# A change to a kernel

A Trainium2 kernel in raw Bass. Each change is traced through the code before it is run; then its result is given, and at the end why.

## The inputs

From the reference program:

~~~python
kernel_name = 'mk_prb_d1_jaxref_r8_8b0793'
~~~

The reference program's inputs, by name, type and shape:

~~~text
L0_attn_x: float32 [8, 512, 128]
L0_attn_Wq_down: float32 [128, 1024]
L0_attn_Wk_down: float32 [128, 1024]
L0_attn_Wv_down: float32 [128, 1024]
L0_attn_Wq_up_c: float32 [64, 4]
L0_attn_Wq_up_e: float32 [64, 4]
L0_attn_Wk_up_c: float32 [64, 4]
L0_attn_Wk_up_e: float32 [64, 4]
L0_attn_Wv_up: float32 [64, 8]
L0_attn_Wc: float32 [128, 128]
L0_ffn_Wqkv: float32 [6, 128, 3072]
L0_ffn_q_scale: float32 [6, 64]
L0_ffn_k_scale: float32 [6, 64]
L0_ffn_Wo: float32 [6, 1024, 128]
L0_ffn_ln_g: float32 [6, 128]
L0_ffn_ln_b: float32 [6, 128]
L0_ffn_W1: float32 [6, 128, 682]
L0_ffn_b1: float32 [6, 682]
L0_ffn_W2: float32 [6, 341, 128]
L0_ffn_b2: float32 [6, 128]
~~~

## The kernel

This version passes the check below. Parts that the changes do not touch are left out, as marked.

~~~python
import math
from contextlib import ExitStack
import numpy as np
import concourse.bass as bass
from concourse import mybir
F32, F32R, BF16 = mybir.dt.float32, mybir.dt.float32r, mybir.dt.bfloat16
ACT = mybir.ActivationFunctionType
ALU = mybir.AluOpType
AX = mybir.AxisListType
P = 128
B, T, C = 8, 512, 128
TT = T // P
NTOK = B * T
HEADS, DA, LAT = 16, 8, 64
DEPTH, D, WIN = 6, 64, 32
# ... lines 16 to 23 left out
def shape_constants():
# ... lines 25 to 27 left out
    t = np.arange(T, dtype=f32)
    freqs = (t[:, None] * inv_freq[None, :]).astype(f32)
    freqs = np.concatenate([freqs, freqs], -1)
    base = ((half + f32(0.4 * D)) / f32(1.4 * D)).astype(f32)
    power = ((t - T // 2) / (WIN // 2)).astype(f32)
    scale = (base[None, :] ** power[:, None]).astype(f32)
# ... lines 34 to 40 left out
    rot = rot.reshape(TT, P, 2, 2, D).transpose(1, 0, 2, 3, 4).astype(f32)
# ... lines 42 to 45 left out
    ca = np.concatenate([np.ones((T, 4), f32), np.cos(fr)], -1)
    sa = np.concatenate([np.zeros((T, 4), f32), np.sin(fr) * s4], -1)
    ca, sa = np.tile(ca, (1, HEADS)).T, np.tile(sa, (1, HEADS)).T
    qs = f32(1.0 / math.sqrt(DA))
    crot = np.stack([ca * qs, sa * qs, ca, sa], 1).astype(f32)
    row, key = np.arange(P), np.arange(2 * WIN)
    q = row % WIN
    ok = (key[None] >= q[:, None]) & (key[None] <= q[:, None] + WIN)
    first = ok & (key[None] >= WIN)
# ... lines 55 to 66 left out
def build(nc, ins, out, layers=DEPTH):
    ctx = ExitStack()
    with ctx:
# ... lines 70 to 73 left out
        scratch = nc.dram_tensor("x_plus_causal", [B, TT, P, C], F32, kind="Internal").ap()
        xd = ins["x"].rearrange("b (t p) c -> b p t c", p=P)
        qk_rows = nc.dram_tensor("qk_rows", [2, 2, P, 4, T], F32R, kind="Internal").ap().bitcast(F32)
# ... lines 77 to 79 left out
        xT = sb("xT", [NTOK])
        ident = sb("ident", [P])
        identb = sb("identb", [P], BF16)
        lmask = sb("lmask", [2, HP * 2 * WIN], BF16)
# ... lines 84 to 94 left out
        rot = sb("rot", [TT, 2, 2, D])
        rots = sb("rots", [TT, 2, 2, D])
        qks = sb("qks", [2, 2, D])
        xs = sb("xs", [WIN + T])
        xwin = sb("xwin", [TT, 2, 4, P], F32R)
        p2 = sb("p2", [2, HP, 2, 2 * WIN], F32R)
# ... lines 101 to 104 left out
        at = [0]
# ... lines 106 to 113 left out
        ysb = take(2, 8, HEADS * WIN)
# ... lines 115 to 117 left out
        xw = take(TT, 2, C)
        qbd = take(2, HP, 4, 2, WIN)
        kT = take(HP, WIN + T)
        assert at[0] <= AREA
        at[0] = 0
# ... lines 123 to 126 left out
        ld, lrs = take(B, T), take(B, T)
        at[0] = at_ln
        gg = take(2, 3, 512)
        uu = take(2, 3, 512)
        assert at[0] <= AREA - 4096 - HP * (WIN + T)
        at[0] = 0
        et0, et1, et2 = take(2, 4, T), take(2, 4, T - P), take(2, 4, T - P)
        v32 = take(2, TT * 4 * 2, 2, 32)
        crot = take(4, T)
        ra, rb_ = take(2, T), take(2, T)
        ysum, yraw, yT = take(T), take(T), take(2, T)
# ... lines 138 to 143 left out
        xres = take(2, TT, C)
        assert at[0] <= AREA
        xb = ysum
        wd = area[:, NTOK:NTOK + 3 * HP * P].rearrange("p (a b c) -> p a b c", a=3, b=HP)
        xtok = area[:, 0:NTOK].rearrange("p (n c) -> p n c", c=C)
        lx = xn_all.rearrange("p (b t) -> p b t", t=T)
        final = area[:, AREA - 2 * NTOK:AREA].rearrange("p (s b t c) -> p s b t c", s=2, b=B, t=TT)
        lnm, lnv, lnr = sb("lnm", [NTOK // P]), sb("lnv", [NTOK // P]), sb("lnr", [NTOK // P])
        mlp = p2[:, :, :, :, :].rearrange("p a b c d -> p (a b c d)").rearrange("p (s e t) -> p s e t", s=2, e=2)
        mlp_hi, mlp_lo = mlp[:, 0], mlp[:, 1]
        split_qk = mlp
        stacks = xwin[:, :, :, :, :].rearrange("p a b c d -> p (a b c d)").rearrange("p (s g t) -> p s g t", s=2, g=4)
        qm = xwin[:, :, :, :, :].rearrange("p a b c d -> p (a b c d)").rearrange("p (n x t) -> p n x t", n=4, x=2)
        stack_q = wqk_hi[:, :].rearrange("p (g t) -> p g t", g=4)
        stack_k = wqk_lo[:, :].rearrange("p (g t) -> p g t", g=4)
        mrows = ptT[:, :, 0:2, :]
        xs_hi, xs_lo = xwin[:, :, 0, 0, :], xwin[:, :, 1, 0, :]
        chunks = [stacks[:, i // 4, i % 4, :] for i in range(8)]
        chunks += [ptT[:, i // 2, 4 * (i % 2):4 * (i % 2) + 4, :].rearrange("p a b -> p (a b)") for i in range(4)]
        uu_hi = [chunks[0:3], chunks[3:6]]
        uu_lo = [chunks[6:9], chunks[9:12]]
        spare = sb("spare", [28])
        banks = ctx.enter_context(nc.psum_tensor("bank", [P, 8, 512], F32))
        ps = [banks[:, i, :] for i in range(8)]
        pj, rbank, sbank, tbank, ybank, mbank = ps[0:2], ps[2], ps[3], ps[4], ps[5:7], ps[7]
        S = {n: sem(n) for n in (
            "const", "xload0", "xload1", "xload2", "xload3", "c_weights", "eps_set", "wo_zero", "w_loaded", "w_loaded2", "w1_loaded", "w2_loaded",
            "wcomb_mm", "wcomb_ready",
            "ln0_mean", "ln0_sq", "ln0_rstd", "ln0_x", "xn_tr", "xT_ready", "xs_zero",
            "rows_set", "rows_out0", "rows_out1", "qk_out", "mx_out", "v32_zero", "v32_set", "nmx_zero", "c_proj", "c_half", "c_rope", "c_split",
            "stack_q0", "stack_q1", "stack_q2", "stack_q3", "stack_k0", "stack_k1", "stack_k2", "stack_k3", "qm_ready", "v_mm", "v_half",
            "rows_read", "rows_read_act", "c_s1", "c_mt", "c_mh", "mrow0", "mrow1", "mrow2", "mrow3",
            "c_s2", "c_exp", "c_sel", "c_pv", "c_perm", "c_inv", "c_yraw", "yT_ready", "ca_mm", "res_in", "ca_out",
            "kT_zero", "w_split", "w_split_h", "w_split_a", "rots_ready", "wvo_mm", "wvo_ready", "xs_part", "xs_high", "xs_ready",
            "proj", "sq", "rotd", "ssq", "ssq_raw", "guard_set", "ln_part", "rn", "add", "qn", "tr", "ev", "score",
            "smax", "sub", "masked", "exp", "ssum", "srec", "pn", "pt", "ptev", "yy", "yev",
            "xwt", "xwev", "oo", "xupd",
            "lx", "lx_zero", "lmean", "ldif", "lsq", "lvar", "lln", "lrs", "xn", "bias", "b1_ready", "mhi", "mlo", "gate", "gelu", "aa",
            "uu", "uh", "ul", "w2_split", "down", "mx",
            "f_in", "f_tr", "f_sum", "f_out",
        )}
        block = ctx.enter_context(nc.Block())
        def pipeline(eng, step):
            for t in range(LAG):
                step(t, 0, 0)
            with eng.Fori(0, B - 2) as i:
                for t in range(LAG, LAG + TT):
                    step(t, i, 1)
            for t in range(LAG, LAG + 2 * TT):
                step(t, B - 2, 2)
        def behind(t, i, part, lag):
            s = t - lag
            if (part == 0 and s < 0) or (part == 2 and s >= 2 * TT):
                return None
            return s % TT, i + s // TT
        SLOTS = B * 4
        FIRST, LAST = -7, 4 * (B - 1) + 9
        def valid(a):
            return 0 <= a < B
        def slot(n):
            return 0 <= n < SLOTS
        by_act = ("v", "perm")
        turn, ordinal, count = {}, {}, {"rows_read": 0, "rows_read_act": 0}
        order = []
# ... lines 208 to 231 left out
        def _(sp):
# ... lines 233 to 288 left out
            for l in range(layers + 1):
# ... lines 290 to 293 left out
                sp.wait_ge(S["w_split"], l * 8)
                sp.wait_ge(S["wvo_mm"], l * 4)
# ... lines 296 to 299 left out
                sp.dma_start(qks[:, :, :, :], ins["qks"][source].unsqueeze(0).to_broadcast([P, 2, 2, D])).then_inc(S["w_loaded"], 16)
                if l == layers:
                    break
                sp.wait_ge(S["mx"], l * B)
# ... lines 304 to 318 left out
        def _(pe):
# ... lines 320 to 326 left out
            for b in range(B):
# ... lines 328 to 337 left out
                for t in range(TT):
                    m = nc.tensor.transpose(ps[b % 4][:, t * P:(t + 1) * P], xtok[:, b * TT + t, :], ident[:, :])
# ... lines 340 to 347 left out
            def project_causal(a, side):
                o = free_banks("rope", a, side)
                for i in range(2):
                    mm(o[:, i, :], wcomb[:, 2 * side + i, :], xT[:, a * T:(a + 1) * T]).then_inc(S["c_proj"], 1)
            def causal_values(a):
                o = free_banks("v", a)
                for t in range(TT):
                    m = mm(o[:, 0, t * P:(t + 1) * P], xT[:, a * T + t * P:a * T + (t + 1) * P], wcomb[:, 4, :])
# ... lines 356 to 364 left out
            def causal_out(a):
                o = free_banks("out", a)
                pe.wait_ge(S["yT_ready"], 2 * a + 2)
                for t in range(TT):
# ... lines 369 to 371 left out
            def rows_of_scores(n, u):
                hg, x, qt = n % 4, u % 2, TT - 1 - u // 2
# ... lines 374 to 385 left out
            def columns_of_scores(n, p):
# ... lines 387 to 393 left out
                for kt, c0 in blocks:
                    for g, rows in ((0, low), (1, high)):
                        m = mm(o[g][:, c0:c0 + T - kt * P], stack_k[rows, hg, kt * P:(kt + 1) * P], qm[rows, n % 4, x, kt * P:T],
                               c0 == 0, True)
                        if kt == blocks[-1][0]:
                            m.then_inc(S["c_s2"], 1)
            def weigh_causal(n):
# ... lines 401 to 405 left out
                for kt in range(TT):
                    pe.wait_ge(S["c_sel"], 4 * n + kt + 1)
                    e, c0 = ((et0, 0), (et1, 0), (et2, 0), (et2, 2 * P))[kt]
                    for r in range(4):
                        m = mm(ps[7][32 * r:32 * r + 32, kt * P:T], v32[:, a % 2, (kt * 4 + r) * 2 + hg // 2, hg % 2, :],
                               e[:, n % 2, r, c0:c0 + T - kt * P], hg % 2 == 0 and kt == 0, hg % 2 == 1 and kt == 3)
# ... lines 412 to 451 left out
            with pe.Fori(0, layers) as l:
# ... lines 453 to 463 left out
                def step(t, i, part):
                    def g_of(bt):
                        return l * B + bt
                    def join_weights():
                        if part or t >= 4:
                            return
                        if t == 0:
                            pe.wait_ge(S["wo_zero"], 1)
                            pe.wait_ge(S["mx"], l * B)
                        pe.wait_ge(S["w_loaded"], (l + 1) * (5 * 16))
                        pe.wait_ge(S["wvo_ready"], 4 * l + t)
# ... lines 475 to 478 left out
                        m.then_inc(S["wvo_mm"], 1)
                    def project(c):
                        if not (v := behind(t, i, part, 0)):
                            return
                        tt, bt = v
                        if c == 0:
                            pe.wait_ge(S["xs_ready"], g_of(bt) * 4 + tt + 1)
                        if part == 0 and t == 0:
                            pe.wait_ge(S["w_split"], 8 * l + 2 * c + 2)
                        g = g_of(bt) * 16 + (4 * tt + c)
# ... lines 489 to 491 left out
                        split3(pj[c % 2][:, :], xs_hi[:, tt, :], xs_lo[:, tt, :], wqk_hi[:, w], wqk_lo[:, w])\
                            .then_inc(S["proj"], 1)
                    def turn_qk(c):
                        if not (v := behind(t, i, part, 1)):
                            return
                        tt, bt = v
                        g = g_of(bt) * 16 + (4 * tt + c)
                        pe.wait_ge(S["qn"], g + 7)
                        if c == 3:
                            pe.wait_ge(S["xwev"], g_of(bt) * 4 + tt + 1)
# ... lines 502 to 507 left out
                    def score(wp):
                        if not (v := behind(t, i, part, 2)):
                            return
                        tt, bt = v
                        pe.wait_ge(S["ev"], g_of(bt) * 16 + 4 * tt + 4)
                        if part == 0 and t == 2 and wp == 0:
                            pe.wait_ge(S["sub"], g_of(bt) * 8)
                            mm(sbank[:, :], identb[:, :], lmask[:, 0, :], True, False)
                        else:
                            pe.wait_ge(S["masked"], g_of(bt) * 8 + 2 * tt + wp)
                        for g in range(HP):
                            for x in range(2):
                                hp, w = 2 * (g // 2) + x, wp + 2 * (g % 2)
                                k0 = tt * P + w * WIN
                                m = mm(sbank[64 * x:64 * x + 64, g * 64:(g + 1) * 64],
                                       qbd[:, tt % 2, hp, w, :, :].rearrange("p a b -> p (a b)"),
                                       kT[:, hp, k0:k0 + 2 * WIN], False, x == 1 and g == HP - 1)
                        m.then_inc(S["score"], 1)
                    def turn_p(wp):
                        if not (v := behind(t, i, part, 3)):
                            return
                        tt, bt = v
                        m_ = g_of(bt) * 8 + 2 * tt + wp
# ... lines 531 to 536 left out
                    def weigh(lag, wp):
                        if not (v := behind(t, i, part, lag)):
                            return
                        tt, bt = v
                        m_ = g_of(bt) * 8 + 2 * tt + wp
                        pe.wait_ge(S["ptev"], m_ + 1)
                        pe.wait_ge(S["xwev"], g_of(bt) * 4 + tt + 1)
# ... lines 544 to 551 left out
                    def windows():
                        if not (v := behind(t, i, part, 1)):
                            return
                        tt, bt = v
                        g = g_of(bt) * 4 + tt
                        pe.wait_ge(S["ev"], g * 4 + 3)
                        for wp in range(2):
                            m = nc.tensor.transpose(rbank[:, wp * P:(wp + 1) * P], xs[:, tt * P + wp * WIN:(tt + 1) * P + wp * WIN],
                                                    ident[:, :])
                        m.then_inc(S["xwt"], 1)
                    def project_out(wp):
                        for lag, k in OUT_PARTS[wp]:
                            v = behind(t, i, part, lag)
                            if not v or v[0] % 2 == 0:
                                continue
                            tt, bt = v
                            hf = tt // 2
                            if k == 0:
                                pe.wait_ge(S["yev"], g_of(bt) * 8 + 2 * tt + 2)
                                pe.wait_ge(S["xupd"], g_of(bt) * 2 + hf)
                            for h in range(4 * k, 4 * k + 4):
                                m = mm(mbank[:, 0:256], wvo[:, h, :], ysb[:, hf, :, h * WIN:(h + 1) * WIN],
                                       h == 0, h == HEADS - 1)
                            if k == 3:
                                m.then_inc(S["oo"], 1)
                    if part == 2 and t == LAG + 2 * TT - 1:
                        pe.wait_ge(S["rotd"], (l + 1) * (16 * B) + 1)
                        pe.wait_ge(S["sq"], (l + 1) * (16 * B) + 1)
                        pe.wait_ge(S["ev"], (l + 1) * (16 * B))
                        pe.wait_ge(S["masked"], (l + 1) * (8 * B))
                        for b in range(4):
                            mean(b)
                    for wp in range(2):
# ... lines 585 to 593 stand in the diff
                        project_out(wp)
                    join_weights()
                pipeline(pe, step)
                for b in range(4):
                    if b == 3:
                        pe.wait_ge(S["xupd"], (l + 1) * (2 * B))
                    variance(b)
                    mean(b + 4)
                for b in range(4, B):
                    variance(b)
                pe.wait_ge(S["ldif"], (l + 1) * B)
                pe.wait_ge(S["w1_loaded"], (l + 1) * 16)
                pe.wait_ge(S["w_loaded2"], (l + 1) * (9 * 16))
                for c, (f0, fn) in enumerate(FCH):
                    for j, f in ((c, f0), (3 + c, FF + f0)):
                        m = mm(ps[3][0:fn, j:j + 1], w1[:, f:f + fn], lng[:, 1:2])
                m.then_inc(S["bias"], 1)
                def down(n, e):
                    pe.wait_ge(S["ul"], n * 3 + 3)
                    pe.wait_ge(S["mx"], n - 1 if e else n)
                    for c, (f0, fn) in enumerate(FCH):
                        mm(ps[6 + e][:, :], w2_hi[0:fn, c, :], uu_hi[e][c][0:fn], c == 0, False)
                        mm(ps[6 + e][:, :], w2_hi[0:fn, c, :], uu_lo[e][c][0:fn], False, False)
                        m = mm(ps[6 + e][:, :], w2_lo[0:fn, c, :], uu_hi[e][c][0:fn], False, c == 2)
                    m.then_inc(S["down"], 1)
                def mlp_pair(n0, first):
                    for e in range(2):
# ... lines 621 to 642 left out
                pe.wait_ge(S["w_split_a"], 2 * l + 2)
# ... lines 644 to 649 left out
            for b in range(B):
                pe.wait_ge(S["mx"], (layers - 1) * B + (b + 1 if b < 6 else B))
                for t in range(TT):
                    c0 = b * T + t * P
                    m = nc.tensor.transpose(ps[b][:, t * P:(t + 1) * P], xT[:, c0:c0 + P], ident[:, :])
                m.then_inc(S["f_tr"], 1)
        @block.scalar
        def _(act):
# ... lines 658 to 661 left out
            def turned_tokens(b):
                act.wait_ge(S["xn_tr"], b + 1)
                copy(xT[:, b * T:(b + 1) * T], ps[b % 4][:, :]).then_inc(S["xT_ready"], 1)
# ... lines 665 to 691 left out
            for side in range(2):
                copy(split_qk[:, side, 0, :], krows[:, side:side + 1].to_broadcast([P, T])).then_inc(S["rows_set"], 1)
            def exp_pair(n, p):
# ... lines 695 to 697 left out
                w = T if T_ == 0 else T - P
# ... lines 699 to 753 left out
            def heads_of_weights(l):
                act.wait_ge(S["w_loaded"], (l + 1) * (5 * 16))
                for c in range(4):
                    w = slice(c * 512, (c + 1) * 512)
                    copy(wqk_hi[:, w], wqk_raw[:, w]).then_inc(S["w_split_h"], 1)
# ... lines 759 to 761 left out
            with act.Fori(0, layers) as l:
                def heads_of_tokens(tt, bt):
                    g = (l * B + bt) * 4 + tt
                    act.wait_ge(S["xs_part"], g + 1)
                    c0 = WIN + tt * P
                    copy(xs_hi[:, tt, :], xs[:, c0:c0 + P]).then_inc(S["xs_high"], 1)
# ... lines 768 to 771 left out
                def step(t, i, part):
                    def g_of(bt):
                        return l * B + bt
                    def joined_weights():
                        if part or t >= 4:
                            return
                        act.wait_ge(S["wvo_mm"], 4 * l + t + 1)
                        copy(wvo[:, 4 * t:4 * t + 4, :], mbank[:, :].rearrange("p (a b) -> p a b", a=4))\
                            .then_inc(S["wvo_ready"], 1)
                    def square(c):
                        if not (v := behind(t, i, part, 0)):
                            return
                        tt, bt = v
                        g = g_of(bt) * 16 + (4 * tt + c)
                        act.wait_ge(S["proj"], g + 1)
                        act.wait_ge(S["ssq_raw"], g + 1 - c % 2)
                        nc.scalar.activation(sqb[:, c, :], pj[c % 2][:, :], ACT.Square).then_inc(S["sq"], 1)
                    def norms(lag, half):
                        if not (v := behind(t, i, part, lag)):
                            return
                        tt, bt = v
                        n = (g_of(bt) * 4 + tt) * 2 + half
# ... lines 794 to 800 left out
                        act.wait_ge(S["qn"], (g_of(bt) * 16 + 4 * tt + 2 * half))
                        nc.scalar.activation(rn[:, tt % 2, half, :], lnb[:, tt % 2, half, :], ACT.Exp, scale=-0.5)\
                            .then_inc(S["rn"], 1)
                    def turned_qk(c):
                        if not (v := behind(t, i, part, 1)):
                            return
                        tt, bt = v
                        act.wait_ge(S["tr"], g_of(bt) * 16 + (4 * tt + c) + 4)
                        if part == 0 and t == 1:
                            act.wait_ge(S["kT_zero"], 1)
                        if c == 0:
                            act.wait_ge(S["score"], (g_of(bt) * 4 + tt) * 2)
# ... lines 813 to 817 left out
                        else:
                            m = copy(kT[:, 4 * (c - 2):4 * (c - 2) + 4, WIN + tt * P:WIN + (tt + 1) * P],
                                     rbank[:, :].rearrange("p (j q) -> p j q", j=4))
                        m.then_inc(S["ev"], 1)
                    def exp(lag, wp):
                        if not (v := behind(t, i, part, lag)):
                            return
                        tt, bt = v
                        act.wait_ge(S["sub"], g_of(bt) * 8 + 2 * tt + wp + 1)
                        nc.scalar.activation(dd[:, wp, :], dd[:, wp, :], ACT.Exp).then_inc(S["exp"], 1)
                    def mask_ahead(lag, wp):
                        if not (v := behind(t, i, part, lag)):
                            return
                        tt, bt = v
                        act.wait_ge(S["sub"], g_of(bt) * 8 + 2 * tt + wp + 1)
                        first = tt == TT - 1 and wp == 1
                        copy(sbank[:, :], lmask[:, 0 if first else 1, :]).then_inc(S["masked"], 1)
                    def turned_p(wp):
                        if not (v := behind(t, i, part, 3)):
                            return
                        tt, bt = v
                        m_ = g_of(bt) * 8 + 2 * tt + wp
# ... lines 840 to 842 left out
                    def weighed(lag, wp):
                        if not (v := behind(t, i, part, lag)):
                            return
                        tt, bt = v
                        m_ = g_of(bt) * 8 + 2 * tt + wp
                        act.wait_ge(S["yy"], m_ * 2 + 4)
                        act.wait_ge(S["oo"], g_of(bt) * 2 + tt // 2)
                        pairs_of_windows = ysb[:, tt // 2, 4 * (tt % 2):4 * (tt % 2) + 4, :].rearrange("p (a b) n -> p b a n", b=2)
                        copy(pairs_of_windows[:, wp, :, :], banks[:, 5:7, :]).then_inc(S["yev"], 1)
                    def windows():
                        if not (v := behind(t, i, part, 1)):
                            return
                        tt, bt = v
                        g = g_of(bt) * 4 + tt
                        act.wait_ge(S["xwt"], g + 1)
                        if not (part == 0 and t - 1 < TT):
                            act.wait_ge(S["yy"], g * 4 - 10)
                        copy(xw[:, tt, :, :], rbank[:, 0:256].rearrange("p (w c) -> p w c", w=2)).then_inc(S["xwev"], 1)
                    for wp in range(2):
# ... lines 862 to 871 left out
                        elif not (part == 0 and t == 0) and (v := behind(t, i, part, -1)):
# ... lines 873 to 875 left out
                    if part == 2 and t == LAG + 2 * TT - 1:
# ... lines 877 to 886 left out
                for b in range(4):
                    inverse_deviation(b)
                    square_tokens(b + 4)
                    if b == 1:
                        act.wait_ge(S["w1_loaded"], (l + 1) * 16)
                        act.wait_ge(S["mx"], l * B)
                        copy(w1_hi[:, :], w1).then_inc(S["w_split_a"], 1)
# ... lines 894 to 931 left out
        def _(dve):
            tt_, ts_ = nc.vector.tensor_tensor, nc.vector.tensor_scalar
            def bc(v, shape, axis):
                return v.unsqueeze(axis).to_broadcast(shape)
# ... lines 936 to 939 left out
            for name, n in (("sq", 1), ("rotd", 1), ("ssq_raw", 3), ("add", 1), ("tr", 3), ("score", 2), ("yy", 2),
# ... lines 941 to 945 left out
            def normalise_tokens(q):
                dve.wait_ge(S["ln0_rstd"], 2 * q + 2)
                for i in range(8 * q, 8 * q + 8):
                    m = ts_(xtok[:, i, :], xtok[:, i, :], lnm[:, i:i + 1], lnr[:, i:i + 1], ALU.add, ALU.mult)
                m.then_inc(S["ln0_x"], 1)
            for q in range(4):
                tiles = slice(8 * q, 8 * q + 8)
                dve.wait_ge(S[f"xload{q}"], 16)
                nc.vector.tensor_reduce(lnm[:, tiles], xtok[:, tiles, :], AX.X, ALU.add).then_inc(S["ln0_mean"], 1)
# ... lines 955 to 964 left out
            def rope(a, side):
# ... lines 966 to 968 left out
                tt_(ra[:, side, :], o[:, 0, :], crot[:, 2 * side, :], ALU.mult).then_inc(S["c_half"], 1)
                dve.wait_ge(S["c_proj"], a * 4 + 2 * side + 2)
                dve.wait_ge(S["c_half"], a * 2 + side + 1)
                tt_(rb_[:, side, :], o[:, 1, :], crot[:, 2 * side + 1, :], ALU.mult).then_inc(S["rows_read"], 1)
            def maxima(n, u):
                x, qt = u % 2, TT - 1 - u // 2
# ... lines 975 to 977 left out
                nc.vector.tensor_reduce(nmx[:, n % 2, 0:16].rearrange("p (g x t) -> p g x t", g=2, t=TT)[:, :, x, qt],
                                        rows_banks("unit", n, u)[:, :, 0:(qt + 1) * P], AX.X, ALU.max, negate=True)\
                    .then_inc(S["rows_read"], 1)
            def rests_of_max(n):
                dve.wait_ge(S["c_mh"], n + 1)
                tt_(mrows[0:32, n % 2, 1, :], rows_banks("max", n)[0:32, 0, 0:P], mrows[0:32, n % 2, 0, :].bitcast(F32), ALU.subtract)\
                    .then_inc(S["rows_read"], 1)
            def causal_sum(a):
                dve.wait_ge(S["ca_mm"], a + 1)
                dve.wait_ge(S["res_in"], (a + 1) * 16)
                tt_(xres[:, 1, :, :], rows_banks("out", a)[:, 0, :].rearrange("p (t c) -> p t c", t=TT), xres[:, 0, :, :], ALU.add)\
# ... lines 989 to 1001 left out
                    causal_sum((s - 9) // 4)
                if k == 2 and valid((s + 6) // 4):
                    rope((s + 6) // 4, 1)
                maximum(4)
                maximum(5)
                if k == 1 and valid((s + 7) // 4):
                    rope((s + 7) // 4, 0)
                maximum(6)
                maximum(7)
            dve.wait_ge(S["rows_read"], count["rows_read"])
            nc.vector.memset(xs[:, 0:WIN + 1], 0.0).then_inc(S["xs_zero"], 1)
            def prepare_weights(l):
                dve.wait_ge(S["w_loaded"], (l + 1) * (5 * 16))
                for c in range(4):
                    w = slice(c * 512, (c + 1) * 512)
                    dve.wait_ge(S["w_split_h"], 4 * l + c + 1)
                    tt_(wqk_lo[:, w], wqk_raw[:, w], wqk_hi[:, w].bitcast(F32), ALU.subtract).then_inc(S["w_split"], 2)
                for s in range(2):
                    for u in range(2):
                        m = tt_(rots[:, :, s, u, :], rot[:, :, s, u, :], bc(qks[:, s, u, :], [P, TT, D], 1), ALU.mult)
                m.then_inc(S["rots_ready"], 1)
                dve.wait_ge(S["rots_ready"], l + 1)
            prepare_weights(0)
            with dve.Fori(0, layers) as l:
                def deviation(b):
                    dve.wait_ge(S["lmean"], l * B + b + 1)
                    dve.wait_ge(S["lx"], l * B + b + 1)
                    tt_(ld[:, b, :], lx[:, b, :], ps[b % 4][:, :], ALU.subtract).then_inc(S["ldif"], 1)
# ... lines 1030 to 1057 stand in the diff
                        tt, bt = v
                        g = g_of(bt) * 16 + (4 * tt + c)
                        s = c // 2
                        dve.wait_ge(S["sq"], g + 2)
                        dve.wait_ge(S["add"], g)
                        src = bc(pj[c % 2][:, :].rearrange("p (h d) -> p h d", h=8), [P, 2, 8, D], 1)
                        tt_(t12[:, c % 2, :, :].rearrange("p u (h d) -> p u h d", h=8), src,
                            bc(rots[:, tt, s, :, :], [P, 2, 8, D], 2), ALU.mult).then_inc(S["rotd"], 1)
                    def square_sums(half):
                        if not (v := behind(t, i, part, 0)):
                            return
                        tt, bt = v
                        g = g_of(bt) * 16 + (4 * tt + 2 * half)
                        dve.wait_ge(S["sq"], g + 3)
                        dve.wait_ge(S["ln_part"], g_of(bt) * 8 + 2 * tt + half)
                        nc.vector.tensor_reduce(ssq[:, tt % 2, half, :], sqb[:, 2 * half:2 * half + 2, :].rearrange("p c (h d) -> p (c h) d", h=8), AX.X, ALU.add)\
                            .then_inc(S["ssq_raw"], 2)
                    def shift(wp):
                        if not (v := behind(t, i, part, 2)):
                            return
                        tt, bt = v
                        m_ = g_of(bt) * 8 + 2 * tt + wp
                        dve.wait_ge(S["score"], m_ + 3)
                        s3 = sbank[:, :].rearrange("p (h k) -> p h k", h=HP)
                        nc.vector.tensor_reduce(smax[:, wp, :], s3, AX.X, ALU.max).then_inc(S["smax"], 1)
                        dve.wait_ge(S["smax"], m_ + 1)
                        dve.wait_ge(S["pt"], m_ + 1)
                        tt_(dd[:, wp, :].rearrange("p (h k) -> p h k", h=HP), s3,
                            bc(smax[:, wp, :], [P, HP, 64], 2), ALU.subtract).then_inc(S["sub"], 1)
                    def sums(lag, wp):
                        if not (v := behind(t, i, part, lag)):
                            return
                        tt, bt = v
                        m_ = g_of(bt) * 8 + 2 * tt + wp
                        dve.wait_ge(S["exp"], m_ + 1)
                        d3 = dd[:, wp, :].rearrange("p (h k) -> p h k", h=HP)
                        nc.vector.tensor_reduce(ssum[:, wp, :], d3, AX.X, ALU.add).then_inc(S["ssum"], 1)
                        dve.wait_ge(S["ssum"], m_ + 1)
                        nc.vector.reciprocal(srec[:, wp, :], ssum[:, wp, :]).then_inc(S["srec"], 1)
                    def shift_early():
                        if part == 2 and t == LAG + 2 * TT - 2:
                            dve.wait_ge(S["oo"], (l + 1) * (2 * B))
                            dve.wait_ge(S["xupd"], (l + 1) * (2 * B) - 2)
                            nc.vector.memset(lx[64:128, :, 0:1], 0.0).then_inc(S["lx_zero"], 1)
                            dve.wait_ge(S["lx_zero"], l + 1)
                            for b in range(B - 1):
                                shift_tokens(b)
                    def update():
                        v = behind(t, i, part, LAG)
                        if not v or v[0] % 2 == 0:
                            return
                        tt, bt = v
                        hf = tt // 2
                        dve.wait_ge(S["oo"], g_of(bt) * 2 + hf + 2)
                        dst = xT[:, bass.ds(bt * T + hf * 256, 256)]
                        tt_(dst, mbank[:, 0:256], dst, ALU.add).then_inc(S["xupd"], 1)
                    if part == 2 and t == LAG + 2 * TT - 1:
                        dve.wait_ge(S["pt"], (l + 1) * (8 * B) + 2)
                        dve.wait_ge(S["tr"], (l + 1) * (16 * B) + 3)
                        dve.wait_ge(S["xwev"], (l + 1) * (4 * B))
                        for b in range(4):
                            deviation(b)
                    for wp in range(2):
                        rotate(2 * wp)
                        rotate(2 * wp + 1)
                        sums(3 - wp, 1 - wp)
                        shift(wp)
# ... lines 1125 to 1141 stand in the diff
                    nc.vector.scalar_tensor_tensor(xn_all[:, b * T:(b + 1) * T], ld[:, b, :], lng[:, 0:1], lrs[:, b, :],
                                                   ALU.mult, ALU.mult).then_inc(S["xn"], 1)
                def first_split(e):
                    src = xn_all[:, e * T:(e + 1) * T]
                    dve.wait_ge(S["xn"], l * B + e + 1)
                    nc.vector.tensor_copy(mlp_hi[:, e, :], src).then_inc(S["mhi"], 1)
                    dve.wait_ge(S["mhi"], l * B + e + 1)
                    tt_(mlp_lo[:, e, :], src, mlp_hi[:, e, :].bitcast(F32), ALU.subtract).then_inc(S["mlo"], 1)
                dve.wait_ge(S["xupd"], (l + 1) * (2 * B))
                shift_tokens(B - 1)
                dve.wait_ge(S["w_loaded2"], (l + 1) * (9 * 16))
                deviation(4)
                for b in range(B):
                    if b + 5 < B:
                        deviation(b + 5)
                    if b == 2:
                        dve.wait_ge(S["w_split_a"], 2 * l + 1)
                        tt_(w1_lo[:, :], w1, w1_hi[:, :].bitcast(F32), ALU.subtract).then_inc(S["w_split_a"], 1)
                        first_split(0)
                    gain(b)
                    if b == 3:
                        first_split(1)
                    if b == 5:
                        dve.wait_ge(S["bias"], l + 1)
                        added = ps[3][:, 0:6].rearrange("p (s c) -> p s c", s=2)
                        biases = b1[:, :].rearrange("p (s c) -> p s c", s=2)
                        last = FCH[2][1]
                        tt_(biases[:, :, 0:2], added[:, :, 0:2], biases[:, :, 0:2], ALU.add).then_inc(S["b1_ready"], 1)
                        tt_(biases[0:last, :, 2], added[0:last, :, 2], biases[0:last, :, 2], ALU.add).then_inc(S["b1_ready"], 1)
                dve.wait_ge(S["w2_split"], 2 * l + 1)
                for c, (f0, fn) in enumerate(FCH):
                    m = tt_(w2_lo[0:fn, c, :], w2[0:fn, c, :], w2_hi[0:fn, c, :].bitcast(F32), ALU.subtract)
                m.then_inc(S["w2_split"], 1)
                def split_tokens(n, first, e):
                    dve.wait_ge(S["aa"], (n - 1) * 3)
                    src = xn_all[:, bass.ds(first * T, T)]
                    nc.vector.tensor_copy(mlp_hi[:, e, :], src).then_inc(S["mhi"], 1)
                    dve.wait_ge(S["mhi"], n + 1)
                    tt_(mlp_lo[:, e, :], src, mlp_hi[:, e, :].bitcast(F32), ALU.subtract).then_inc(S["mlo"], 1)
                def gated(n, e, c):
# ... lines 1182 to 1184 left out
                    nc.vector.scalar_tensor_tensor(uu[0:fn, e, c, :], ps[3 + c][0:fn, :], b1[0:fn, c:c + 1],
                                                   gg[0:fn, e, c, :], ALU.add, ALU.mult).then_inc(S["uu"], 1)
                def add_result(n, batch, e):
                    dve.wait_ge(S["down"], n + 1)
                    dst = xT[:, bass.ds(batch * T, T)]
                    nc.vector.scalar_tensor_tensor(dst, ps[6 + e][:, :], lng[:, 2:3], dst, ALU.add, ALU.add)\
                        .then_inc(S["mx"], 1)
# ... lines 1192 to 1194 left out
                with dve.Fori(1, B // 2) as j:
                    for e in range(2):
                        n = l * B + 2 * j + e
                        split_tokens(n, 2 * j + e, e)
                        dve.wait_ge(S["ul"], (n - 2) * 3)
# ... lines 1200 to 1208 left out
            for b in range(B):
                dve.wait_ge(S["f_tr"], b + 1)
                tt_(final[:, 1, b, :, :], ps[b][:, :].rearrange("p (t c) -> p t c", t=TT), final[:, 0, b, :, :], ALU.add)\
                    .then_inc(S["f_sum"], 1)
        @block.gpsimd
        def _(pool):
            pt_ = nc.gpsimd.tensor_tensor
# ... lines 1216 to 1220 left out
            def masked_queries(n):
                pool.wait_ge(S[f"stack_q{n % 4}"], 16 * (n // 4 + 1))
                need(pool, "c_s2", 12 * (n - 3))
                for x in range(2):
                    nc.gpsimd.tensor_tensor(qm[:, n % 4, x, :], stack_q[:, n % 4, :].bitcast(F32),
                                            krows[:, 2 + x:3 + x].to_broadcast([P, T]), ALU.mult).then_inc(S["qm_ready"], 1)
            def causal_part(n, kt):
                pool.wait_ge(S["c_exp"], 12 * n + (4, 8, 12, 12)[kt])
                e, c0 = ((et0, 0), (et1, 0), (et2, 0), (et2, 2 * P))[kt]
                diagonal = e[:, n % 2, :, c0:c0 + P]
                nc.gpsimd.affine_select(diagonal, diagonal, pattern=[[0, 4], [1, P]], compare_op=ALU.is_ge, fill=zero_fill,
                                        base=0, channel_multiplier=-1).then_inc(S["c_sel"], 1)
            zero_fill = nc.gpsimd.to_reg(0.0)
            def turned_sum(a, side):
                pool.wait_ge(S["rows_read"], ordinal["rope", a, side])
                nc.gpsimd.tensor_tensor(ra[:, side, :], ra[:, side, :], rb_[:, side, :], ALU.add).then_inc(S["c_rope"], 1)
            def rests_of_turned(a, side):
                pool.wait_ge(S["c_split"], 4 * a + 2 * side + 1)
                nc.gpsimd.tensor_tensor(split_qk[:, side, 1, :], ra[:, side, :], split_qk[:, side, 0, :].bitcast(F32), ALU.subtract)\
                    .then_inc(S["c_split"], 1)
            def divided(a, j):
                pool.wait_ge(S["c_inv"], 2 * a + j + 1)
                pool.wait_ge(S["c_yraw"], 2 * a + j + 1)
                need(pool, "ca_mm", a)
                nc.gpsimd.tensor_tensor(yT[:, j, :], yraw, ysum, ALU.mult).then_inc(S["yT_ready"], 1)
            for s in range(FIRST, LAST + 1):
                k = s % 4
                if slot(s + 1):
                    masked_queries(s + 1)
                if k == 2 and valid((s + 6) // 4):
                    turned_sum((s + 6) // 4, 0)
                if k == 3 and valid((s + 5) // 4):
                    turned_sum((s + 5) // 4, 1)
                if k == 1 and valid((s - 5) // 4):
                    divided((s - 5) // 4, 0)
                if k == 3 and valid((s - 7) // 4):
                    divided((s - 7) // 4, 1)
                if slot(s - 2):
                    causal_part(s - 2, 0)
                if k == 2 and valid((s + 6) // 4):
                    rests_of_turned((s + 6) // 4, 0)
                if k == 3 and valid((s + 5) // 4):
                    rests_of_turned((s + 5) // 4, 1)
                if slot(s - 2):
                    for kt in range(1, TT):
                        causal_part(s - 2, kt)
            pool.wait_ge(S["ca_out"], B * 16)
# ... lines 1268 to 1277 stand in the diff
                        tt, bt = v
                        g = g_of(bt) * 16 + (4 * tt + c)
                        pool.wait_ge(S["tr"], g)
                        pool.wait_ge(S["rotd"], g + 2)
                        swapped = t12[:, c % 2, 1, :].rearrange("p (h e d) -> p h e d", h=8, e=2)[:, :, ::-1, :]
                        pt_(qn[:, c, :].rearrange("p (h e d) -> p h e d", h=8, e=2),
                            t12[:, c % 2, 0, :].rearrange("p (h e d) -> p h e d", h=8, e=2), swapped, ALU.add)\
                            .then_inc(S["add"], 1)
                    def scale(lag, c):
                        if not (v := behind(t, i, part, lag)):
                            return
                        tt, bt = v
                        g = g_of(bt) * 16 + (4 * tt + c)
                        half = c // 2
                        pool.wait_ge(S["rn"], g_of(bt) * 8 + (2 * tt + half + 1))
                        pool.wait_ge(S["add"], g + 2)
                        r = rn[:, tt % 2, half, 8 * (c % 2):8 * (c % 2) + 8].unsqueeze(2).to_broadcast([P, 8, D])
                        sums_of_heads = qn[:, c, :].rearrange("p (h d) -> p h d", h=8)
                        pt_(sums_of_heads, sums_of_heads, r, ALU.mult).then_inc(S["qn"], 1)
                    def normalise(lag, wp):
                        if not (v := behind(t, i, part, lag)):
                            return
                        tt, bt = v
                        m_ = g_of(bt) * 8 + 2 * tt + wp
                        pool.wait_ge(S["srec"], m_ + 1)
                        pt_(dd[:, wp, :].rearrange("p (h k) -> p h k", h=HP),
                            dd[:, wp, :].rearrange("p (h k) -> p h k", h=HP),
                            srec[:, wp, :].unsqueeze(2).to_broadcast([P, HP, 64]), ALU.mult).then_inc(S["pn"], 1)
                    for wp in range(2):
                        add(2 * wp)
                        scale(1 - wp, 2 - 2 * wp)
# ... lines 1309 to 1314 stand in the diff
                        n = l * B + 2 * j + e
                        for c, (f0, fn) in enumerate(FCH):
                            pool.wait_ge(S["uh"], n * 3 + c + 1)
                            pt_(uu_lo[e][c][0:fn], uu[0:fn, e, c, :], uu_hi[e][c][0:fn].bitcast(F32), ALU.subtract)\
                                .then_inc(S["ul"], 1)
def kernel(L0_attn_x, L0_attn_Wq_down, L0_attn_Wk_down, L0_attn_Wv_down, L0_attn_Wq_up_c, L0_attn_Wq_up_e,
           L0_attn_Wk_up_c, L0_attn_Wk_up_e, L0_attn_Wv_up, L0_attn_Wc, L0_ffn_Wqkv, L0_ffn_q_scale,
           L0_ffn_k_scale, L0_ffn_Wo, L0_ffn_ln_g, L0_ffn_ln_b, L0_ffn_W1, L0_ffn_b1, L0_ffn_W2, L0_ffn_b2):
    import concourse.bacc as bacc
    from concourse.bass_utils import run_bass_kernel_spmd
    f32 = np.float32
    def turned(w):
        return np.asarray(w).T.reshape(HP, P, C).transpose(1, 0, 2)
    def two_heads(parts):
        n = sum(p.shape[1] for p in parts)
        o = np.zeros((P, 2, n), f32)
        o[0:LAT, 0], o[LAT:P, 1] = np.concatenate(parts, 1), np.concatenate(parts, 1)
        return o
    swap4, zero4 = [1, 0, 3, 2], np.zeros((LAT, 4), f32)
    qc, qe, kc, ke, vu = (np.asarray(a) for a in (L0_attn_Wq_up_c, L0_attn_Wq_up_e, L0_attn_Wk_up_c, L0_attn_Wk_up_e,
                                                  L0_attn_Wv_up))
    W, W1, W2 = np.asarray(L0_ffn_Wqkv), np.asarray(L0_ffn_W1), np.asarray(L0_ffn_W2)
    Wo = np.asarray(L0_ffn_Wo).reshape(DEPTH, HP, 2, D, C).transpose(0, 2, 3, 1, 4)
    WvT = W[:, :, 2 * INNER:].transpose(0, 2, 1).reshape(DEPTH, HP, P, C).transpose(0, 2, 1, 3)
    qs, ks = np.asarray(L0_ffn_q_scale), np.asarray(L0_ffn_k_scale)
    half = D // 2
    qks = np.stack([np.stack([s, s], 1) for s in (qs, ks)], 1)
    wc = np.zeros((4, 2, 2 * DA, 2, C), f32)
# ... lines 1343 to 1356 left out
    out = nc.dram_tensor("out", (B, T, C), F32, kind="ExternalOutput").ap()
# ... lines 1358 to 1360 left out
~~~

## The check

Each version is built for the chip and then run in the instruction-level simulator with its race detector on. The run must end, and the outputs must be finite and agree with the reference within bounds. A version can fail by a data race, a semaphore race, a deadlock, NaN or inf, wrong values, a read of memory that it has not written, or a refusal by the build. The simulator fills memory that was never written with NaN and refuses most reads of bytes that still belong to an earlier tile.

## Change 1, to the kernel above

~~~diff
--- before.py
+++ after.py
@@ -585,9 +585,9 @@
                         turn_qk(2 * wp)
                         project(2 * wp)
                         project(2 * wp + 1)
-                        score(wp)
                         turn_p(wp)
                         weigh(4 - wp, 1 - wp)
+                        score(wp)
                         if wp == 1:
                             windows()
                         turn_qk(2 * wp + 1)
@@ -1030,28 +1030,9 @@
                 def shift_tokens(b):
                     nc.vector.tensor_copy(lx[0:64, b, :], xT[0:64, b * T:(b + 1) * T])
                     nc.vector.tensor_copy(lx[64:128, b, 1:T], xT[64:128, b * T:(b + 1) * T - 1]).then_inc(S["lx"], 1)
-                def load_tile(tt, bt, again):
-                    g = (l * B + bt) * 4 + tt
-                    if again:
-                        dve.wait_ge(S["proj"], g * 4 - 12)
-                        dve.wait_ge(S["xwt"], g - 2)
-                    c0, base = WIN + tt * P, bt * T + tt * P
-                    late = 1 if tt == 0 else 0
-                    nc.vector.tensor_copy(xs[0:64, c0:c0 + P], xT[0:64, bass.ds(base, P)])
-                    nc.vector.tensor_copy(xs[64:128, c0 + late:c0 + P], xT[64:128, bass.ds(base - 1 + late, P - late)])\
-                        .then_inc(S["xs_part"], 1)
-                def rests_of_tile(tt, bt):
-                    g = (l * B + bt) * 4 + tt
-                    c0 = WIN + tt * P
-                    dve.wait_ge(S["xs_high"], g + 1)
-                    tt_(xs_lo[:, tt, :], xs[:, c0:c0 + P], xs_hi[:, tt, :].bitcast(F32), ALU.subtract)\
-                        .then_inc(S["xs_ready"], 1)
                 def step(t, i, part):
                     def g_of(bt):
                         return l * B + bt
-                    def load_next():
-                        if v := behind(t, i, part, -2):
-                            load_tile(*v, not (part == 0 and t + 2 < TT))
                     def rotate(c):
                         if not (v := behind(t, i, part, 0)):
                             return
@@ -1125,17 +1106,8 @@
                         square_sums(wp)
                         if wp == 0:
                             update()
-                            if not (part == 0 and t == 0) and (v := behind(t, i, part, -1)):
-                                rests_of_tile(*v)
-                        else:
-                            load_next()
                     shift_early()
                 dve.wait_ge(S["mx"], l * B)
-                dve.wait_ge(S["xs_zero"], 1)
-                load_tile(0, 0, False)
-                rests_of_tile(0, 0)
-                load_tile(1, 0, False)
-                rests_of_tile(1, 0)
                 pipeline(dve, step)
                 def gain(b):
                     dve.wait_ge(S["lrs"], l * B + b + 1)
@@ -1268,10 +1240,30 @@
             pool.wait_ge(S["wcomb_ready"], 5)
             nc.gpsimd.memset(qbd.rearrange("p a b c d e -> p (a b c d e)"), 0.0)
             nc.gpsimd.memset(kT[:, :, 0:WIN], 0.0).then_inc(S["kT_zero"], 1)
+            pool.wait_ge(S["xs_zero"], 1)
             with pool.Fori(0, layers) as l:
+                def load_tile(tt, bt, again):
+                    g = (l * B + bt) * 4 + tt
+                    if again:
+                        pool.wait_ge(S["proj"], g * 4 - 12)
+                        pool.wait_ge(S["xwt"], g - 2)
+                    c0, base = WIN + tt * P, bt * T + tt * P
+                    late = 1 if tt == 0 else 0
+                    nc.gpsimd.tensor_copy(xs[0:64, c0:c0 + P], xT[0:64, bass.ds(base, P)])
+                    nc.gpsimd.tensor_copy(xs[64:128, c0 + late:c0 + P], xT[64:128, bass.ds(base - 1 + late, P - late)])\
+                        .then_inc(S["xs_part"], 1)
+                def rests_of_tile(tt, bt):
+                    g = (l * B + bt) * 4 + tt
+                    c0 = WIN + tt * P
+                    pool.wait_ge(S["xs_high"], g + 1)
+                    pt_(xs_lo[:, tt, :], xs[:, c0:c0 + P], xs_hi[:, tt, :].bitcast(F32), ALU.subtract)\
+                        .then_inc(S["xs_ready"], 1)
                 def step(t, i, part):
                     def g_of(bt):
                         return l * B + bt
+                    def load_next():
+                        if v := behind(t, i, part, -2):
+                            load_tile(*v, not (part == 0 and t + 2 < TT))
                     def add(c):
                         if not (v := behind(t, i, part, 0)):
                             return
@@ -1309,6 +1301,15 @@
                         scale(1 - wp, 3 - 2 * wp)
                         normalise(3 - wp, 1 - wp)
                         add(2 * wp + 1)
+                        if wp == 1:
+                            load_next()
+                        elif not (part == 0 and t == 0) and (v := behind(t, i, part, -1)):
+                            rests_of_tile(*v)
+                pool.wait_ge(S["mx"], l * B)
+                load_tile(0, 0, False)
+                rests_of_tile(0, 0)
+                load_tile(1, 0, False)
+                rests_of_tile(1, 0)
                 pipeline(pool, step)
                 with pool.Fori(0, B // 2) as j:
                     for e in range(2):
~~~

### Trace

1. The hunks, in order.
- PE step: `score(wp)` moves behind `turn_p(wp)` and `weigh(4 - wp, 1 - wp)`. It touches `sbank`, `tbank`, `ybank` and, among others, the semaphores `score`, `masked`, `ev`, `ptev`, `pt`, `yy`.
- DVE loses `load_tile`, `rests_of_tile` and `load_next`, with their waits on `proj`, `xwt` and `xs_high`.
- DVE loses the calls, the four prologue calls and the `xs_zero` wait. It keeps the `mx` wait.
- Pool gains the `xs_zero` wait and the same three functions. They read `xT`, `xs`, `xs_hi`, write `xs` and `xs_lo`, and increment `xs_part` and `xs_ready`.
- Pool calls `rests_of_tile` at the end of wp 0 and `load_next` at the end of wp 1. The prologue sits behind `mx >= l * B`.

2. Operands. `xs`, `xT` and `xwin` are all SBUF, so GpSimd touches no PSUM. `xs_lo` is an F32R view, and Pool computes it as an F32 tensor minus a bitcast head. `rests_of_turned` has that form with `split_qk[:, side, 1, :]`. The Trainium skill does not say whether GpSimd may write F32R, so that line is the only support. The copies start at partitions 0 and 64, the same for input and output. No allocation changes.

3. Counts. `xs_part` and `xs_ready` still gain one per tile. The prologue covers tiles 0 and 1, `load_next` starts at tile t+2, and `rests_of_tile` at lag -1 skips t = 0. Layer 0 trip t = 1 gives tile 2 with `xs_high >= 3`, and its load ran at t = 0. The totals stay at 32 a layer.

4. Does the late `score` close a cycle on PE? `weigh(4, 1)` waits on `ptev` from a `turn_p` of the step before. `weigh(3, 0)` waits on `ptev` of `turn_p(0)` in the same step. `turn_p` needs `pn`, which rests on scores of step t-1. DVE `shift(wp)` waits `score >= m_ + 3` and `pt >= m_ + 1`, both raised by PE before anything that depends on the shift. `project(2)` needs `rotate(0)`, which precedes `shift(0)`. ACT `turned_qk(0)` waits on `score`, but PE's `score(wp)` waits only on `ev` of tile t-2 and on `masked`, or on `sub` in its place for the first score of a layer. The ACT order, lines 862 to 875, is left out. A cycle would need `turned_p` placed behind an exp that depends on the delayed score, and the printed lines show none.

5. Does Pool's new position close a cycle? `rests_of_tile` for tile t+1 waits on ACT's `heads_of_tokens`, which waits on the load Pool issued in step t-1. PE consumes `xs_ready` only at step t+1. `load_next` for tile s waits `proj >= 4s - 12`, all projections of tile s-4, and `xwt >= s - 2`, windows of tile s-3, issued in step s-2, the current one. PE `windows()` sits after `score(1)` and waits `ev >= g * 4 + 3`, which needs `qn` from Pool's `scale` calls, all earlier in Pool's order. Across layers Pool runs the MLP loop before it waits on `mx`. No deadlock follows from the printed waits.

6. Overwrite of `xs`. Who reads tile slot tt before the reload? PE windows are covered by `xwt`. ACT's head copy and Pool's `rests_of_tile` of tile s-4 precede `xs_ready`, which precedes `proj >= 4s - 12`. The read in `rests_of_tile` after the loads goes through `xs_part` then `xs_high`. The `xs_part` increment sits on the second copy only, as before. The Trainium skill, "GPSIMD Engine Reference", states that core k serves its own 16 partitions in every instruction; the first copy is finished core by core before the second completes. The zeroed column `WIN` of the upper half is covered by `pool.wait_ge(S["xs_zero"], 1)`.

7. First read of `xT` on Pool, layer 0. `mx >= 0` is empty. ACT writes `xT` in `turned_tokens`, PE projects from it, and `ca_out >= B * 16` lies downstream of those projections. If the causal part leaves the window input in `xT` unchanged, that wait closes it. At later layers `mx >= l * B` covers every `add_result`.

8. `xT` against `update()`. DVE writes `dst = xT[:, bass.ds(bt * T + hf * 256, 256)]` after `oo >= g_of(bt) * 2 + hf + 2`. Which Pool loads read those bytes? For batch 0, hf 0, the write covers columns 0 to 255.
- Tile 0 reads columns 0 to 127, and 0 to 126 in the upper half.
- Tile 1 reads 128 to 255, and 127 to 254.
- Tile 2 has base 256 and `late = 0`, so the upper half reads 255 to 382. Column 255 belongs to hf 0.
- For hf 1, columns 256 to 511, tile 0 of the next batch has `late = 1` and starts at `base`, so it stays outside.

Before the change DVE itself issued the tile 2 load ahead of the update. A semaphore chain must order the read before the write.

9. The chain. `oo` carries a start value set in lines left out; the `+ 2` in its wait fits one preset. `update()` for tile 1 waits on the `oo` raised by `project_out` at k = 3 for tile 1, which needs `yev` of tile 1's weigh, at lag 3 or 4, so step 4 or later. PE reached that point after `project(0)` of step 2, which waited `xs_ready >= 3`. That increment follows `xs_high >= 3`, which follows `xs_part >= 3`, the completion of tile 2's load. Load, `xs_part`, ACT, `xs_high`, Pool, `xs_ready`, PE, `oo`, DVE: the read is ordered before the write. For batch 3, tile 2 has g = 14 and the same chain with `xs_ready >= 15` at step 14, ahead of `oo` at step 17 or later. For batch 7 of the last layer the values are g = 47·4 + 2 = 190 and `xs_ready >= 191`. The suspicion closes on `pe.wait_ge(S["xs_ready"], ...)`.

10. Overwrite of `xwin` by Pool. `xs_lo[:, tt, :]` of tile s replaces that of tile s-4, read by PE projections. The load of tile s waited `proj >= 4s - 12` on the same engine, earlier. In the first four tiles of a layer `xwin` still served as `chunks` for `uu_hi` and `uu_lo`, read by `down`. `mx >= l * B` follows `down` of the last batch, and Pool now waits on it directly. ACT's `xs_hi` write inherits it through `xs_part`. In layer 0 `xwin` served as `qm`, written by Pool and read by `columns_of_scores`, all upstream of `ca_out`.

11. What DVE lost. Its remaining accesses to `xT` are `update`, `shift_tokens` and `add_result`. Pool's loads of layer l all precede `oo` of the last half, and `add_result` comes later still. DVE no longer waits on `xs_zero`, but it no longer touches `xs` in the loop. The `proj` wait stood for tile s-4, which `rotate`'s wait on `sq` already exceeds. The later `score` leaves `sbank` guarded by `masked` and `score`, and `qbd` by ACT's wait on `score`.

12. Weighing. No printed line yields an unordered access, a cycle or an illegal operand. The riskiest new access is Pool's read of `xT` column 255 for tile 2 against DVE's `update()`, closed by PE's wait on `xs_ready` ahead of `oo`. The remaining doubt lies in the ACT order left out and in waits in lines 531 to 551. The version is expected to pass.

Verdict before the run: it passes the check (chance of passing: 77 in 100).

### Result

The version failed with a data race.

~~~text
RaceCondition: Serialization hazard (Pool instruction with Q7 core 4 writing SBUF partitions 64-79 then Pool instruction with Q7 core 0 writing SBUF partitions 64-79): the earlier instruction is Pool instruction #250 and engine Pool is only synchronized with Pool instructions through #248 when the current instruction issues; two Q7 cores both reading, or both writing, the same 16 SBUF partitions at the same time can corrupt data and hang the Pool engine (seen on trn2 hardware). Make the Pool engine wait for the earlier instruction's completion before it issues the current one.
Earlier instruction:
I-12067 :  PL Memset out=[dt.float32@sb_area_set+21504:[[25856, 128], [544, 8], [1, 32]]] mode=Const constant=0  update:S[s_kT_zero]++1
Current instruction:
I-12078 :  PL TensorCopy out=[dt.float32@sb_xs_set+34849:[[544, 64], [1, 127]]] in=[dt.float32@sb_xT_set+262144:[[4096, 64], [1, 127]]]  update:S[s_xs_part]++1
~~~

## Trying a fix

The earlier line is the `kT_zero` memset, #250, on all partitions: core 4 writes 64-79. The current line is `load_tile(0, 0, False)`'s second copy: 34849 = 64*544 + 33, so it starts at partition 64, and core 0 writes 64-79. Pool is synchronized only through #248. Moving that copy to Pool set this off. Each such copy needs Pool's earlier full-height work finished before it, and its own completion awaited before later full-height work. The memset needs a `kT_zero` wait; `rests_of_tile(0, 0)` before tile 1 needs `xs_ready`; `add(3)` before `load_next` needs `add`. For loaded tile g, four adds for each of g-1 tiles plus one preset give 4g-3. An `xs_part` wait ends `load_tile`. In later layers `mx` already covers the `ul` work through `down`.

~~~diff
--- before.py
+++ after.py
@@ -1242,4 +1242,5 @@
             nc.gpsimd.memset(kT[:, :, 0:WIN], 0.0).then_inc(S["kT_zero"], 1)
             pool.wait_ge(S["xs_zero"], 1)
+            pool.wait_ge(S["kT_zero"], 1)
             with pool.Fori(0, layers) as l:
                 def load_tile(tt, bt, again):
@@ -1253,4 +1254,5 @@
                     nc.gpsimd.tensor_copy(xs[64:128, c0 + late:c0 + P], xT[64:128, bass.ds(base - 1 + late, P - late)])\
                         .then_inc(S["xs_part"], 1)
+                    pool.wait_ge(S["xs_part"], g + 1)
                 def rests_of_tile(tt, bt):
                     g = (l * B + bt) * 4 + tt
@@ -1264,4 +1266,5 @@
                     def load_next():
                         if v := behind(t, i, part, -2):
+                            pool.wait_ge(S["add"], g_of(v[1]) * 16 + 4 * v[0] - 3)
                             load_tile(*v, not (part == 0 and t + 2 < TT))
                     def add(c):
@@ -1309,4 +1312,5 @@
                 load_tile(0, 0, False)
                 rests_of_tile(0, 0)
+                pool.wait_ge(S["xs_ready"], l * (4 * B) + 1)
                 load_tile(1, 0, False)
                 rests_of_tile(1, 0)
~~~

The waits fence every Pool copy that starts at partition 64 on both sides. Each names an increment that Pool has already issued, so none should close a cycle; for tile 2 of layer 0 the `add` count is 5, one preset and four adds. Nothing is allocated and no count changes. What remains is a second fault that the first one hid, in the ACT order left out or in the moved `score`. That weighs less than the closed fault. Chance of passing: 77 in 100.

The patched version passed the check.

The pass confirms that the missing order round the copies that start at partition 64 was the fault, and the check met no second one; the patched version was not run on a chip. It is a cure and keeps the loads on Pool. After the two prologue loads the `xs_part` wait adds nothing, since `rests_of_tile` waits on `xs_high`. No hunk was tested alone.

## Why change 1 failed

Two Q7 cores must not both read, or both write, the same 16 partitions at once, even where the bytes differ. The rule comes from the message. The Trainium skill, "GPSIMD Engine Reference", adds that consecutive Pool instructions are no barrier between cores. Before the change these copies ran on DVE, which has no Q7 cores. Whether two cores meet on a chip depends on timing, and this version was not run on one.

The trace in hindsight. Step 6 went wrong: "core k serves its own 16 partitions in every instruction; the first copy is finished core by core before the second completes". It assumed that mapping for a copy starting at partition 64, which the message contradicts, and passed over the cited page's warning that a core starts the next instruction while others still write. Its conclusion about the two copies stands: by the same page an instruction completes only when all eight cores have signalled, so `xs_part` on the second copy covers the first.

Step 2 noted "The copies start at partitions 0 and 64" and checked legality only. Its remark "that line is the only support" was wrong too, without bearing on the failure: `masked_queries` already writes `qm`, a view of the same F32R `xwin`, on Pool. No step compared the start partitions of the loads with those of their Pool neighbours: the diff prints both memsets just above the first, and the only printed wait on `kT_zero` was ACT's. The `add` before `load_next` and the one after it were open in the same way. Steps 7 and 10 tested byte overlap alone, and step 12 concluded "No printed line yields an unordered access". The counts of steps 3, 5 and 9 hold, and the patched version passed without touching the moved `score`.

To carry over. When an instruction moves onto GpSimd, compare its start partition with those of the Pool instructions before and after it, since the cores are counted from the start partition. Where two different cores would both read, or both write, the same 16 partitions, check that the earlier instruction has completed before Pool issues the later one, even where the bytes are disjoint. Waits on other engines' semaphores do not give that order unless their chain passes through the earlier Pool instruction or a later one of Pool's that covers it.
